# A change to a kernel

A Trainium2 kernel in raw Bass. Each change is traced through the code before it is run; then its result is given, and at the end why.

## The inputs

The reference program's inputs, by name, type and shape:

~~~text
x: float32 [8, 128, 16, 16]
L0_conv_Wq: float32 [128, 128]
L0_conv_bq: float32 [128]
L0_conv_Wk: float32 [128, 128]
L0_conv_bk: float32 [128]
L0_conv_Wv: float32 [128, 128]
L0_conv_bv: float32 [128]
L1_conv_w_in: float32 [256, 128]
L1_conv_b_in: float32 [256]
L1_conv_dw_w: float32 [224, 1, 7, 7]
L1_conv_dw_b: float32 [224]
L1_conv_pw0_w: float32 [64, 32]
L1_conv_pw0_b: float32 [64]
L1_conv_pw1_w: float32 [128, 64]
L1_conv_pw1_b: float32 [128]
L1_conv_w_out: float32 [128, 128]
L1_conv_b_out: float32 [128]
~~~

## The kernel

This version passes the check below. Parts that the changes do not touch are left out, as marked.

~~~python
from contextlib import ExitStack
# ... lines 2 to 58 stand in the diff
        out[name] = (at, at + n)
        at += n
# ... lines 61 to 66 stand in the diff
            return ctx.enter_context(nc.sbuf_tensor(name, shape, dt))
        def sem(name):
            return ctx.enter_context(nc.semaphore(name))
        x_sb = sb("x_sb", [C, B, H, W])
        x1 = sb("x1", [C, B, H, W])
        x1n = sb("x1n", [C, B, HW])
# ... lines 73 to 143 stand in the diff
        mean2 = sb("mean2", [C, B])
# ... lines 145 to 151 stand in the diff
        unread = bank[5]
        def ecol(name, rows=C):
            a, b = E_COL[name]
            return e_sb[0:rows, a:b]
        def lcol(name, rows=C):
            a, b = L_COL[name]
# ... lines 158 to 164 stand in the diff
        normed_done, qk_ps, v_ps, q_done, k_done, v_done = (
            sem("normed_done"), sem("qk_ps"), sem("v_ps"), sem("q_done"), sem("k_done"), sem("v_done"))
        score_ps, score_done, exp_done, pnorm_done = sem("score_ps"), sem("score_done"), sem("exp_done"), sem("pnorm_done")
        pT_ps, pT_done, o_ps = sem("pT_ps"), sem("pT_done"), sem("o_ps")
        ysum_done, mean2_ps, v2_done, var2_ps = sem("ysum_done"), sem("mean2_ps"), sem("v2_done"), sem("var2_ps")
# ... lines 170 to 233 stand in the diff
            for k in range(NCH):
# ... lines 235 to 268 stand in the diff
                             x1[:, first:end].rearrange("c b h w -> c b (h w)")).then_inc(stored, 16)
            sp.wait_ge(stored, 16 * 4)
        @block.gpsimd
        def _(pool):
            for n, k in enumerate(POOL_CHUNKS):
                im, half = slice(k * IPC, (k + 1) * IPC), slice(n * IPC, (n + 1) * IPC)
                pool.wait_ge(x_in[k], 16)
                xs = x_sb[:, im].rearrange("p b h w -> p (b h w)").rearrange("p (n s) -> p n s", s=2)
                nc.gpsimd.tensor_tensor(pairs[:, half], xs[:, :, 0], xs[:, :, 1], ALU.add).then_inc(pairs_done, 1)
                pool.wait_ge(pairs_done, n + 1)
# ... lines 279 to 321 stand in the diff
            for k in range(NCH):
# ... lines 323 to 338 stand in the diff
            act.wait_ge(gavg_in, 16)
            nc.scalar.activation(warm[:, 0:1], g_sb[:, 0:1], ACT.Sqrt)
            act.wait_ge(early_in, 16)
            act.wait_ge(var_ps, 1)
            nc.scalar.activation(std[:, :], psV[:, 0:B], ACT.Sqrt, bias=ecol("eps")).then_inc(std_done, 1)
            nc.scalar.activation(warm[:, 1:2], g_sb[:, 0:1], ACT.Exp)
            act.wait_ge(qk_ps, 1)
            nc.scalar.activation(q_sb[:, :], psQ[:, 0:C], ACT.Identity, bias=ecol("bq")).then_inc(q_done, 1)
            act.wait_ge(score_done, 1)
            nc.scalar.activation(probs[:, :], score[:, :], ACT.Exp, bias=nmax[:, :], accum_out=rsum[:, :]
                                 ).then_inc(exp_done, 1)
# ... lines 350 to 362 stand in the diff
            act.wait_ge(affine_done, 1)
            for b in ACT_IMAGES:
                if b // IPC in POOL_RESIDUAL:
# ... lines 366 to 409 stand in the diff
                               ).then_inc(y_done[0], 1)
        @block.vector
        def _(dve):
            steps = [0]
            def mark(ins):
                steps[0] += 1
                ins.then_inc(dve_step, 1)
                return steps[0]
            def link(ins):
                dve.wait_ge(dve_step, mark(ins))
            for k in range(NCH):
                dve.wait_ge(x_in[k], 16)
                for b in range(k * IPC, (k + 1) * IPC):
                    nc.vector.bn_stats(st[:, b, :], x_sb[:, b, :, :].rearrange("p h w -> p (h w)")
                                       ).then_inc(stats_done, 1)
            def column_sums(k):
                im = slice(k * IPC, (k + 1) * IPC)
                return nc.vector.tensor_reduce(
                    colsum[:, im], x_sb[:, im].rearrange("p b h (v s) -> p b h v s", s=S), AX_X, ALU.add)
# ... lines 429 to 431 left out
            link(nc.vector.tensor_tensor(dev[:, :, :], st[:, :, 1:6:3],
                                         psM[:, 0:B].unsqueeze(2).to_broadcast([C, B, 2]), ALU.subtract))
            link(nc.vector.tensor_tensor(dev2[:, :, :], dev[:, :, :], dev[:, :, :], ALU.mult))
            nc.vector.scalar_tensor_tensor(vpart[:, :, :], st[:, :, 2:6:3], 2.0 / HW, dev2[:, :, :],
                                           ALU.mult, ALU.add).then_inc(vpart_done, 1)
            dve.wait_ge(colsum_pool, len(POOL_CHUNKS))
            link(nc.vector.tensor_reduce(
                sums[:, 0, :, :], colsum[:, :, :, :].rearrange("p b (u s) v -> p (b u) v s", s=S), AX_X, ALU.add))
            def centre(half):
                return nc.vector.scalar_tensor_tensor(
                    centred[:, half, :, :], sums[:, half, :, :], 1.0 / H,
                    psM[:, 0:B].unsqueeze(2).to_broadcast([C, B, H]), ALU.mult, ALU.subtract)
            def normalise(half):
                nc.vector.tensor_tensor(normed[:, half, :, :], centred[:, half, :, :],
                                        a1[:, :].unsqueeze(2).to_broadcast([C, B, H]), ALU.mult
# ... lines 447 to 451 left out
            link(nc.vector.tensor_reduce(sums[:, 1, :, :], colsum[:, :, :, :], AX_X, ALU.add))
            dve.wait_ge(early_in, 16)
            dve.wait_ge(qk_ps, 2)
            nc.vector.tensor_scalar(k_sb[:, :], psK[:, 0:C], ecol("bk"), None, ALU.add).then_inc(k_done, 1)
            link(centre(1))
            dve.wait_ge(score_ps, 1)
            link(nc.vector.scalar_tensor_tensor(score[:, :], psS[:, 0:C], float(C) ** -0.5, ecol("offmask"),
                                                ALU.mult, ALU.add))
            nc.vector.tensor_reduce(nmax[:, :], score[:, :], AX_X, ALU.max, negate=True).then_inc(score_done, 1)
# ... lines 461 to 464 left out
            nc.vector.tensor_scalar(vbias[:, :], ecol("bv"), float(W), None, ALU.mult).then_inc(vbias_done, 1)
            dve.wait_ge(exp_done, 1)
            link(nc.vector.reciprocal(rinv[:, :], rsum[:, :]))
            nc.vector.tensor_scalar(pnorm[:, :], probs[:, :], rinv[:, :], None, ALU.mult).then_inc(pnorm_done, 1)
            link(nc.vector.tensor_tensor(mdiff[:, :], mdiff[:, :], mdiff[:, :], ALU.mult))
            nc.vector.scalar_tensor_tensor(m2[:, :], mdiff[:, :], HW / 4.0, m2[:, :], ALU.mult, ALU.add)
            link(nc.vector.scalar_tensor_tensor(rcen[:, :, :], msum[:, :].unsqueeze(2).to_broadcast([C, B, H]),
                                                -W / 2.0, sums[:, 1, :, :], ALU.mult, ALU.add))
            dve.wait_ge(pT_ps, 1)
            nc.vector.tensor_copy(pT[:, :], psP[:, 0:C]).then_inc(pT_done, 1)
            squared = mark(nc.vector.tensor_tensor(rcen[:, :, :], rcen[:, :, :], rcen[:, :, :], ALU.mult))
            dve.wait_ge(vbias_done, 1)
            xrow_there = mark(nc.vector.tensor_scalar(xrow[:, :, :], sums[:, 1, :, :], 1.0 / W, vbias[:, :],
                                                      ALU.mult, ALU.add))
            dve.wait_ge(dve_step, squared)
            rsq_there = mark(nc.vector.tensor_reduce(rsq[:, :], rcen[:, :, :], AX_X, ALU.add))
            dve.wait_ge(o_ps, 1)
            dve.wait_ge(dve_step, xrow_there)
            yrow_there = mark(nc.vector.scalar_tensor_tensor(
                yrow[:, :, :].rearrange("p b h -> p (b h)"), psO[:, 0:C], float(W),
                xrow[:, :, :].rearrange("p b h -> p (b h)"), ALU.mult, ALU.add))
            dve.wait_ge(dve_step, rsq_there)
            within_there = mark(nc.vector.scalar_tensor_tensor(within[:, :], rsq[:, :], -1.0 / W, m2[:, :],
                                                               ALU.mult, ALU.add))
            dve.wait_ge(dve_step, yrow_there)
            nc.vector.tensor_reduce(ysum[:, :], yrow[:, :, :], AX_X, ALU.add).then_inc(ysum_done, 1)
            nc.vector.tensor_scalar(o_sb[:, :, :].rearrange("p b h -> p (b h)"), psO[:, 0:C], ecol("bv"),
                                    float(W), ALU.add, ALU.mult).then_inc(o_done, 1)
            dve.wait_ge(dve_step, within_there)
            nc.vector.tensor_scalar(within[:, :], within[:, :], 0.0, None, ALU.max)
            dve.wait_ge(o_done, 1)
            def residual(k):
                im = slice(k * IPC, (k + 1) * IPC)
                return nc.vector.tensor_tensor(
                    x1[:, im].rearrange("p b h w -> p (b h) w"), x_sb[:, im].rearrange("p b h w -> p (b h) w"),
                    o_sb[:, im].rearrange("p b h -> p (b h)").unsqueeze(2).to_broadcast([C, IPC * H, W]), ALU.add)
            dve.wait_ge(mean2_ps, 1)
            link(nc.vector.scalar_tensor_tensor(yd[:, :, :], psM[:, 0:B].unsqueeze(2).to_broadcast([C, B, H]),
                                                -8.0 / (GN * H), yrow[:, :, :], ALU.mult, ALU.add))
            link(nc.vector.tensor_tensor(yd2[:, :, :], yd[:, :, :], yd[:, :, :], ALU.mult))
            link(nc.vector.tensor_reduce(yq[:, :], yd2[:, :, :], AX_X, ALU.add))
            nc.vector.scalar_tensor_tensor(v2[:, :], yq[:, :], float(W), within[:, :], ALU.mult, ALU.add
                                           ).then_inc(v2_done, 1)
            nc.vector.tensor_scalar(mean2[:, :], psM[:, 0:B], 8.0 / (GN * H), None, ALU.mult)
# ... lines 509 to 511 left out
            for b in range(B):
                if b // IPC in POOL_RESIDUAL:
                    dve.wait_ge(x1_pool, POOL_RESIDUAL.index(b // IPC) + 1)
                if b not in ACT_IMAGES:
                    nc.vector.tensor_scalar(x1n[:, b, :], x1[:, b, :, :].rearrange("p h w -> p (h w)"),
                                            mean2[:, b:b + 1], a2[:, b:b + 1], ALU.subtract, ALU.mult
                                            ).then_inc(x1n_dve, 1)
# ... lines 519 to 565 stand in the diff
                    ecol("pw1_b"), image(dw[2], b), ALU.add, ALU.mult).then_inc(h2_done, 1)
            dve.wait_ge(x1_biased, NCH)
            for b in range(B // 2, B):
                dve.wait_ge(out_ps, b + 1)
                nc.vector.tensor_tensor(x1[:, b], x1[:, b], last_out(b), ALU.add).then_inc(y_done[1], 1)
        @block.tensor
        def _(pe):
            mm = nc.tensor.matmul
            gavg = g_sb[:, :]
            def keep_warm(n):
                for _ in range(n):
                    mm(unread[:, 0:C], gavg, gavg, start=True, stop=True)
# ... lines 578 to 580 left out
            mm(psM[:, 0:B], gavg, st[:, :, 1], start=True, stop=False)
            mm(psM[:, 0:B], gavg, st[:, :, 4], start=False, stop=True).then_inc(mean_ps, 1)
            keep_warm(WARM[1])
            pe.wait_ge(vpart_done, 1)
            mm(psV[:, 0:B], gavg, vpart[:, :, 0], start=True, stop=False)
            mm(psV[:, 0:B], gavg, vpart[:, :, 1], start=False, stop=True).then_inc(var_ps, 1)
# ... lines 587 to 589 left out
            mm(psQ[:, 0:C], ecol("wq"), normed[:, 0, :, :], start=True, stop=True).then_inc(qk_ps, 1)
            mm(psK[:, 0:C], ecol("wk"), normed[:, 0, :, :], start=True, stop=True).then_inc(qk_ps, 1)
            pe.wait_ge(q_done, 1)
            pe.wait_ge(k_done, 1)
            mm(psS[:, 0:C], q_sb[:, :], k_sb[:, :], start=True, stop=True).then_inc(score_ps, 1)
            keep_warm(WARM[3])
            pe.wait_ge(normed_done, 2)
            mm(psVt[:, 0:C], normed[:, 1, :, :], ecol("wv"), start=True, stop=True).then_inc(v_ps, 1)
            keep_warm(WARM[4])
            pe.wait_ge(pnorm_done, 1)
            nc.tensor.transpose(psP[:, 0:C], pnorm[:, :], ecol("ident")).then_inc(pT_ps, 1)
            pe.wait_ge(pT_done, 1)
            pe.wait_ge(v_done, 1)
            mm(psO[:, 0:C], v_sb[:, :], pT[:, :], start=True, stop=True).then_inc(o_ps, 1)
            keep_warm(WARM[5])
            pe.wait_ge(ysum_done, 1)
            mm(psM[:, 0:B], gavg, ysum[:, :], start=True, stop=True).then_inc(mean2_ps, 1)
            keep_warm(WARM[6])
            pe.wait_ge(v2_done, 1)
            mm(psV[:, 0:B], gavg, v2[:, :], start=True, stop=True).then_inc(var2_ps, 1)
            keep_warm(WARM[7])
            pe.wait_ge(late_in, 16)
            for b in range(IPC):
                pe.wait_ge(x1n_dve, b + 1)
                ins = mm(bank[0][:, b * HW:(b + 1) * HW], lcol("w_in")[:, 0:C], x1n[:, b, :], start=True, stop=True)
            ins.then_inc(inA_ps, 1)
            for k in range(1, NCH):
                pe.wait_ge(x1n_dve, x1n_need[k][0])
                pe.wait_ge(x1n_act, x1n_need[k][1])
                mm(bank[k][:, :], lcol("w_in")[:, 0:C], x1n[:, k * IPC:(k + 1) * IPC, :], start=True, stop=True
                   ).then_inc(inA_ps, 1)
# ... lines 621 to 651 stand in the diff
                   start=True, stop=False)
            for b in range(B):
                pe.wait_ge(h2_done, b + 1)
                mm(last_out(b), lcol("w_out"), image(dw[2], b), start=(b >= B // 2),
                   stop=(b >= B // 2 or b % IPC == IPC - 1)).then_inc(out_ps, 1)
def kernel(**inputs):
    import numpy as np
    import concourse.bacc as bacc
    from concourse.bass_utils import run_bass_kernel_spmd
    a = {k: np.ascontiguousarray(v) for k, v in inputs.items()}
    L0 = {k[8:]: v for k, v in a.items() if k.startswith("L0_conv_")}
    L1 = {k[8:]: v for k, v in a.items() if k.startswith("L1_conv_")}
    p = np.arange(C)
    same_group = (p[:, None] // GN == p[None, :] // GN)
    same_image = (p[:, None] // H == p[None, :] // H)
    early = np.zeros((C, E_N), np.float32)
    late = np.zeros((C, L_N), np.float32)
# ... lines 669 to 702 stand in the diff
    out = nc.dram_tensor("out_0", (B, C, H, W), F32, kind="ExternalOutput").ap()
    build(nc, *args, out)
    r = run_bass_kernel_spmd(nc, [{f"in_{n}": v for n, v in arrays.items()}], core_ids=[0])
    return r.results[0]["out_0"]
~~~

## The check

Each version is built for the chip and then run in the instruction-level simulator with its race detector on. The run must end, and the outputs must be finite and agree with the reference within bounds. A version can fail by a data race, a semaphore race, a deadlock, NaN or inf, wrong values, a read of memory that it has not written, or a refusal by the build. The simulator fills memory that was never written with NaN and refuses most reads of bytes that still belong to an earlier tile.

## Change 1, to the kernel above

~~~diff
--- before.py
+++ after.py
@@ -2,57 +2,45 @@
 import concourse.bass as bass
 from concourse import mybir
 F32 = mybir.dt.float32
-F32R = mybir.dt.float32r
 ALU = mybir.AluOpType
 ACT = mybir.ActivationFunctionType
 AX_X = mybir.AxisListType.X
 C = 128
 B, H, W = 8, 16, 16
 HW = H * W
-NTOK = B * HW
 S = 4
 GN = 4
 K = 7
 PAD = K // 2
-GC = C // H
-PITCH = W + PAD
-ROW = 160
 BW = B * W
 CH = 512
-NCH = NTOK // CH
+NCH = 4
 IPC = CH // HW
-QUAD = 4
 EPS = 1e-5
+OFF_BLOCK = -1e30
 POOL_CHUNKS = (0, 1, 3)
-POOL_RESIDUAL_AT = 3
 POOL_RESIDUAL = (1, 2, 3)
 ACT_IMAGES = (3, 5, 7)
 WARM = (6, 2, 6, 5, 2, 3, 3, 5)
-DVE_BLOCKS = [(0, c) for c in range(5, GC)] + [(3, c) for c in range(6)]
-POOL_BLOCKS = [(q, c) for q in (1, 2) for c in range(GC)]
-ACT_BLOCKS = [(0, c) for c in range(5)] + [(3, c) for c in range(6, GC)] + [(q, c) for q in (4, 5) for c in range(GC)]
-ACT_HEAD = 5
-COUT = 16
-H0_TWICE_AT = 9
-H0_HI_AT, PW0_AFTER, P0_AT, H1_HI_AT = 6, 14, 15, 17
-ROWS = IPC * H + (IPC - 1) * PAD
-STACK = PAD + (ROWS + 2 * PAD) * PITCH
-OFF_BLOCK = -1e30
 DIMS = (C // 4, C // 2, C)
-DVE_CH = 32
-DVE_AT = DIMS[2] - DVE_CH
-MOVED_BY_DVE = (0, 1)
-ACCS = 2
-PARTS = ((0, 0, 4, 0, 32), (1, 0, 4, 0, 64), (1, 32, 4, 1, 0), (2, 0, DVE_AT // GC, 1, 32))
-GROUPS = [(part, j) for part in PARTS for j in range(part[2])]
-G0 = [[part[0] for part, _ in GROUPS].index(s) for s in range(3)]
-NGR = [[part[0] for part, _ in GROUPS].count(s) for s in range(3)]
-NG = sum(NGR)
-NQ = NG // QUAD
-EARLY = [("wq", C), ("wk", C), ("wv", C), ("ident", C), ("offmask", C), ("blk", GC),
+T = 4
+CPT = C // (T * H)
+SIDE = C // T
+GCH = T * CPT
+RCH = T * GCH
+ROUNDS = [(s, n) for s in range(3) for n in range(DIMS[s] // RCH)]
+NR = len(ROUNDS)
+NG = NR * T
+SETS = 8 // T
+TAP_ORDER = (3, 0, 1, 2, 4, 5, 6)
+ROUNDS_OF = [[r for r, (s, _) in enumerate(ROUNDS) if s == st] for st in range(3)]
+PW0_AFTER = 4
+H0_AFTER = 3
+POOL_BACK = 4
+EARLY = [("wq", C), ("wk", C), ("wv", C), ("ident", C), ("offmask", C),
          ("bq", 1), ("bk", 1), ("bv", 1), ("b_inA", 1), ("b_inB", 1), ("pw0_b", 1), ("pw1_b", 1),
          ("b_out", 1), ("eps", 1), ("dw_b", NG)]
-LATE = [("dve_taps", K * K), ("dve_bias", 1), ("w_in", 2 * C), ("pw0", DIMS[1]), ("pw1", C), ("w_out", C)]
+LATE = [("w_in", 2 * C), ("pw0", DIMS[1]), ("pw1", C), ("w_out", C)]
 def columns(layout):
     at, out = 0, {}
     for name, n in layout:
@@ -61,6 +49,10 @@
     return out, at
 E_COL, E_N = columns(EARLY)
 L_COL, L_N = columns(LATE)
+def in_place(n, j, i, c):
+    return n * RCH + j + T * (CPT * i + c)
+def out_place(n, i, j, c):
+    return n * RCH + i + T * (CPT * j + c)
 def build(nc, x, gavg, early, late, taps, out):
     with ExitStack() as ctx:
         def sb(name, shape, dt=F32):
@@ -73,71 +65,47 @@
         g_sb = sb("g_sb", [C, C])
         e_sb = sb("e_sb", [C, E_N])
         l_sb = sb("l_sb", [C, L_N])
-        taps_sb = sb("taps_sb", [C, NG, K, H])
-        toep = sb("toep", [C, NG, K, GC, H])
-        abcA = sb("abcA", [C, H, ROW])
-        abcB = sb("abcB", [C, H, ROW])
-        cin = sb("cin", [C, NG, ROW])
-        cout = x1n[:, :, :].rearrange("p b n -> p (b n)").rearrange("p (g n) -> p g n", n=BW)
-        dw = [sb("dw0", [C, H, BW]),
-              x_sb[:, :, :, :].rearrange("p b h w -> p (b h w)").rearrange("p (h n) -> p h n", h=H),
-              sb("dw2", [C, H, BW])]
-        abcU = sb("abcU", [C, NCH, STACK])
-        stack = sb("stack", [C, STACK])
-        acc = sb("acc", [C, ACCS, ROWS, W])
-        summed = sb("summed", [C, IPC, HW])
-        p0 = abcA[:, :, :].rearrange("p h r -> p (h r)")[0:DIMS[1], 0:NTOK].rearrange("p (k h n) -> p k h n", k=NCH, h=H)
-        dwU = abcU[:, :, :].rearrange("p k n -> p (k n)")[:, 0:NTOK].rearrange(
-            "p (b h w) -> p b h w", b=B, h=H)
-        parts = sb("parts", [C, H, BW], F32R)
-        parts0 = parts[:, :, :].rearrange("p h n -> p (h n)").rearrange("p (k n) -> p k n", k=NCH)
-        pw0_parts = sb("pw0_parts", [C, DIMS[1]], F32R)
-        pw1_hi, pw1_lo = (sb(n, [2 * DIMS[1], C], F32R) for n in ("pw1_hi", "pw1_lo"))
-        room = [[t[:, :, :].rearrange("p h n -> p (h n)"), 0] for t in (dw[0], dw[2])]
-        def tmp(*shape):
-            n = 1
-            for d in shape:
-                n *= d
-            r = next(r for r in room if r[1] + n <= NTOK)
-            at, r[1] = r[1], r[1] + n
-            names = "abc"[:len(shape)]
-            dims = {m: d for m, d in zip(names, shape)}
-            return r[0][:, at:at + n].rearrange(f"p ({' '.join(names)}) -> p {' '.join(names)}", **dims)
+        toep = sb("toep", [C, NR, T, K, SIDE])
+        abcA = sb("abcA", [C, H, BW])
+        abcB = sb("abcB", [C, H, BW])
+        cin = sb("cin", [C, NG, BW])
+        cout = sb("cout", [C, NG, BW])
+        dw = [sb("dw0", [C, H, BW]), sb("dw1", [C, H, BW]), sb("dw2", [C, H, BW])]
         st = sb("st", [C, B, 6])
-        colsum = tmp(B, H, S)
-        sums = tmp(2, B, H)
-        pairs = tmp(len(POOL_CHUNKS) * IPC, HW // 2)
+        colsum = sb("colsum", [C, B, H, S])
+        sums = sb("sums", [C, 2, B, H])
+        pairs = sb("pairs", [C, len(POOL_CHUNKS) * IPC, HW // 2])
         dev = sb("dev", [C, B, 2])
         dev2 = sb("dev2", [C, B, 2])
         vpart = sb("vpart", [C, B, 2])
         std = sb("std", [C, B])
         warm = sb("warm", [C, 3])
         a1 = sb("a1", [C, B])
-        centred = tmp(2, B, H)
-        normed = tmp(2, B, H)
-        q_sb = tmp(C)
-        k_sb = tmp(C)
-        v_sb = tmp(C)
-        score = tmp(C)
+        centred = sb("centred", [C, 2, B, H])
+        normed = sb("normed", [C, 2, B, H])
+        q_sb = sb("q_sb", [C, C])
+        k_sb = sb("k_sb", [C, C])
+        v_sb = sb("v_sb", [C, C])
+        score = sb("score", [C, C])
         nmax = sb("nmax", [C, 1])
-        probs = tmp(C)
+        probs = sb("probs", [C, C])
         rsum = sb("rsum", [C, 1])
         rinv = sb("rinv", [C, 1])
-        pnorm = tmp(C)
-        pT = tmp(C)
-        o_sb = tmp(B, H)
+        pnorm = sb("pnorm", [C, C])
+        pT = sb("pT", [C, C])
+        o_sb = sb("o_sb", [C, B, H])
         mdiff = sb("mdiff", [C, B])
         msum = sb("msum", [C, B])
         m2 = sb("m2", [C, B])
-        rcen = tmp(B, H)
+        rcen = sb("rcen", [C, B, H])
         rsq = sb("rsq", [C, B])
         within = sb("within", [C, B])
         vbias = sb("vbias", [C, 1])
-        xrow = tmp(B, H)
-        yrow = tmp(B, H)
+        xrow = sb("xrow", [C, B, H])
+        yrow = sb("yrow", [C, B, H])
         ysum = sb("ysum", [C, B])
-        yd = tmp(B, H)
-        yd2 = tmp(B, H)
+        yd = sb("yd", [C, B, H])
+        yd2 = sb("yd2", [C, B, H])
         yq = sb("yq", [C, B])
         v2 = sb("v2", [C, B])
         std2 = sb("std2", [C, B])
@@ -145,7 +113,6 @@
         a2 = sb("a2", [C, B])
         b2 = sb("b2", [C, B])
         bank = [ctx.enter_context(nc.psum_tensor(f"bank{i}", [C, CH], F32)) for i in range(8)]
-        conv_bank = [bank[4], bank[5], bank[6]]
         psM, psV = bank[6], bank[7]
         psQ, psK, psVt, psS = bank[0], bank[1], bank[2], bank[3]
         psP, psO = bank[4], bank[0]
@@ -158,7 +125,7 @@
             return l_sb[0:rows, a:b]
         x_in = [sem(f"x_in{i}") for i in range(NCH)]
         gavg_in, early_in, late_in = sem("gavg_in"), sem("early_in"), sem("late_in")
-        taps_in = [sem(f"taps_in{i}") for i in range(3)]
+        taps_in = [sem(f"taps_in{r}") for r in range(NR)]
         pairs_done, colsum_pool = sem("pairs_done"), sem("colsum_pool")
         stats_done, mean_ps, vpart_done, var_ps = sem("stats_done"), sem("mean_ps"), sem("vpart_done"), sem("var_ps")
         std_done, std2_done = sem("std_done"), sem("std2_done")
@@ -170,64 +137,62 @@
         affine_done, vbias_done = sem("affine_done"), sem("vbias_done")
         x1n_dve, x1n_act = sem("x1n_dve"), sem("x1n_act")
         inA_ps, inB_ps, inA_done, inB_done = sem("inA_ps"), sem("inB_ps"), sem("inA_done"), sem("inB_done")
-        toep_dve, toep_pool, toep_act = sem("toep_dve"), sem("toep_pool"), sem("toep_act")
-        inU_done, stack_in, tap_step, stack_done, stack_back = (
-            sem("inU_done"), sem("stack_in"), sem("tap_step"), sem("stack_done"), sem("stack_back"))
-        moved_dve, moved_act = sem("moved_dve"), sem("moved_act")
-        h0_twice = [sem("h0_twice_01"), sem("h0_twice_23")]
-        p0_done, h1_hi_done, h1_lo_done = sem("p0_done"), sem("h1_hi_done"), sem("h1_lo_done")
-        pw_hi_done, pw_lo_done = sem("pw_hi_done"), sem("pw_lo_done")
-        h0_hi_done, h0_lo_done = sem("h0_hi_done"), sem("h0_lo_done")
-        o_done, x1_pool, x1_biased = sem("o_done"), sem("x1_pool"), sem("x1_biased")
         cin_in = [sem(f"cin_in{g}") for g in range(NG)]
-        conv_ps, conv_done = sem("conv_ps"), sem("conv_done")
-        dw_in = [sem(f"dw_in{i}") for i in range(3)]
+        conv_ps, conv_act, conv_dve = sem("conv_ps"), sem("conv_act"), sem("conv_dve")
+        dw_in = [sem(f"dw_in{r}") for r in range(NR)]
+        dw_in_act = sem("dw_in_act")
         h0_done, pw0_ps, h1_done, pw1_ps, h2_done, out_ps = (
             sem("h0_done"), sem("pw0_ps"), sem("h1_done"), sem("pw1_ps"), sem("h2_done"), sem("out_ps"))
+        o_done, x1_pool, x1_biased = sem("o_done"), sem("x1_pool"), sem("x1_biased")
         y_done = [sem("y_act"), sem("y_dve")]
         stored = sem("stored")
         dve_step = sem("dve_step")
-        pads_done = sem("pads_done")
         x1n_need = []
         for k in range(NCH):
             upto = range((k + 1) * IPC)
             x1n_need.append((len([b for b in upto if b not in ACT_IMAGES]), len([b for b in upto if b in ACT_IMAGES])))
-        def inner(t):
-            return t[:, :, PAD:PAD + B * PITCH].rearrange("p h (b s) -> p b h s", s=PITCH)[:, :, :, 0:W]
         def pair(t, k):
             return t[:, :, k * IPC * W:(k + 1) * IPC * W]
-        def channels(tile, first, g):
-            (_, _, n, _, _), j = GROUPS[g]
-            return tile[first + j:first + j + n * (GC - 1) + 1:n, :, :]
-        def send_back(queue, g):
-            stage, first = GROUPS[g][0][0:2]
-            queue.dma_start(channels(dw[stage], first, g), cout[:, g % COUT, :]).then_inc(dw_in[stage], 16)
         def image(t, b):
             return t[:, :, b * W:(b + 1) * W]
+        def by_image(t, k):
+            return pair(t, k).rearrange("p h (b w) -> p b h w", w=W)
         def last_out(b):
             i, at = ((4 + b // IPC, b % IPC * HW) if b < B // 2 else ((6, 7, 0, 1)[b - B // 2], 0))
             return bank[i][:, at:at + HW].rearrange("p (h w) -> p h w", h=H)
-        def move_back(copy, k, done):
-            copy(pair(dw[2][DVE_AT:C], k).rearrange("p h (b w) -> p b h w", w=W),
-                 dwU[DVE_AT:C, k * IPC:(k + 1) * IPC]).then_inc(done, 1)
-        def parts_of(k, s):
-            return parts0[:, k].rearrange("p (h n) -> p h n", h=H) if s == 0 else pair(parts, k)
-        def take_first_bits(k, s):
-            return nc.scalar.copy(parts_of(k, s)[0:DIMS[s]], pair(dw[s][0:DIMS[s]], k))
-        def take_last_bits(k, s):
-            return nc.gpsimd.tensor_tensor(parts_of(k, s)[DIMS[s]:2 * DIMS[s]], pair(dw[s][0:DIMS[s]], k),
-                                           parts_of(k, s)[0:DIMS[s]].bitcast(F32), ALU.subtract)
-        def cout_free(eng, g):
-            if g >= COUT:
-                s = GROUPS[g - COUT][0][0]
-                eng.wait_ge(dw_in[s], 16 * NGR[s])
-        def wait_matrices(eng, q):
-            for blocks, done in ((DVE_BLOCKS, toep_dve), (POOL_BLOCKS, toep_pool), (ACT_BLOCKS, toep_act)):
-                if any(b[0] == q for b in blocks):
-                    eng.wait_ge(done, 1 + max(i for i, b in enumerate(blocks) if b[0] == q))
-        def matrices_at(q, c):
-            at = slice(q * QUAD, (q + 1) * QUAD)
-            return toep[:, at, :, c, :], taps_sb[:, at], ecol("blk")[:, c:c + 1]
+        def pw0_bank(k):
+            return bank[4 + k]
+        def turn(r):
+            return r + (r > PW0_AFTER)
+        def conv_bank(r, i):
+            return bank[turn(r) % SETS * T + i]
+        ACT_BANKS, DVE_BANKS = range(T // 2), range(T // 2, T)
+        PER = T // 2
+        def source(r, j):
+            s, n = ROUNDS[r]
+            tile, first = ((abcA, DIMS[0]), (abcA, 2 * DIMS[0]), (abcB, 0))[s]
+            at = first + in_place(n, j, 0, 0)
+            return tile[at:at + T * (GCH - 1) + 1:T]
+        def target(r, i):
+            s, n = ROUNDS[r]
+            at = out_place(n, i, 0, 0)
+            return dw[s][at:at + T * (GCH - 1) + 1:T]
+        def wait_evicted(eng, r, i):
+            if i in ACT_BANKS:
+                eng.wait_ge(conv_act, r * PER + i + 1)
+            else:
+                eng.wait_ge(conv_dve, r * PER + i - PER + 1)
+        def send_back(eng, r, i, done):
+            wait_evicted(eng, r, i)
+            eng.dma_start(target(r, i), cout[:, r * T + i, :]).then_inc(done, 16)
+        def wait_back(eng, s):
+            for r in ROUNDS_OF[s]:
+                eng.wait_ge(dw_in[r], 16 * (T if r < NR - 1 else PER))
+            if s == 2:
+                eng.wait_ge(dw_in_act, 16 * PER)
+        def conv_bias(r, i):
+            at = E_COL["dw_b"][0] + r * T + i
+            return e_sb[:, at:at + 1]
         block = ctx.enter_context(nc.Block())
         @block.sync
         def _(sp):
@@ -235,34 +200,18 @@
                 sp.dma_start(x_sb[:, k * IPC:(k + 1) * IPC, :, :].rearrange("c b h w -> c b (h w)"),
                              x[k * IPC:(k + 1) * IPC].rearrange("b c h w -> c b (h w)")).then_inc(x_in[k], 16)
             sp.dma_start(e_sb[:, :], early).then_inc(early_in, 16)
-            for s in range(3):
-                sp.dma_start(taps_sb[:, G0[s]:G0[s] + NGR[s]], taps[:, G0[s]:G0[s] + NGR[s]]).then_inc(taps_in[s], 16)
             sp.dma_start(l_sb[:, :], late).then_inc(late_in, 16)
-            sp.wait_ge(pads_done, 1)
-            def send_stack(k):
-                sp.wait_ge(inU_done, k + 1)
-                sp.dma_start(stack[k:k + NCH * (DVE_CH - 1) + 1:NCH, :], abcU[DVE_AT:C, k, :]).then_inc(stack_in, 16)
-            for k in range(NCH - 1):
-                send_stack(k)
-            for g in range(NG):
-                tile, first = GROUPS[g][0][3:5]
-                sp.wait_ge((inA_done, inB_done)[tile], NCH)
-                sp.dma_start(cin[:, g, :], channels((abcA, abcB)[tile], first, g)).then_inc(cin_in[g], 16)
-                if g == 0:
-                    send_stack(NCH - 1)
-            for g in range(G0[1], NG):
-                if g == NG - 2:
-                    sp.wait_ge(stack_done, 1)
-                    sp.dma_start(dwU[DVE_AT:C].rearrange("p b h w -> p (b h w)"),
-                                 summed[:, :, :].rearrange("p b n -> p (b n)")).then_inc(stack_back, 16)
-                sp.wait_ge(conv_done, g + 1)
-                send_back(sp, g)
-                if g - H0_TWICE_AT in range(NCH // 2):
-                    n = g - H0_TWICE_AT
-                    sp.wait_ge(h0_lo_done, 2 * n + 2)
-                    sp.dma_start(parts0[C // 2:C, 2 * n:2 * n + 2].bitcast(F32),
-                                 parts0[0:C // 2, 2 * n:2 * n + 2].bitcast(F32)
-                                 ).then_inc(h0_twice[n], 16)
+            for r in range(NR):
+                sp.dma_start(toep[:, r], taps[:, r]).then_inc(taps_in[r], 16)
+            for r in range(NR):
+                sp.wait_ge(inA_done if ROUNDS[r][0] < 2 else inB_done, NCH)
+                for j in range(T):
+                    sp.dma_start(cin[:, r * T + j, :], source(r, j)).then_inc(cin_in[r * T + j], 16)
+            for r in range(POOL_BACK, NR - 1):
+                for i in range(T):
+                    send_back(sp, r, i, dw_in[r])
+            for i in ACT_BANKS:
+                send_back(sp, NR - 1, i, dw_in[NR - 1])
             for first, end, done, n in [(0, 2, 0, 1), (2, 4, 0, 2), (4, 6, 1, 2), (6, 8, 1, 4)]:
                 sp.wait_ge(y_done[done], n)
                 sp.dma_start(out[first:end].rearrange("b c h w -> c b (h w)"),
@@ -279,43 +228,14 @@
                 ps = pairs[:, half].rearrange("p b n -> p (b n)").rearrange("p (n s) -> p n s", s=2)
                 nc.gpsimd.tensor_tensor(colsum[:, im].rearrange("p b h v -> p (b h v)"), ps[:, :, 0], ps[:, :, 1],
                                         ALU.add).then_inc(colsum_pool, 1)
-            nc.gpsimd.memset(abcA[:, :, :], 0.0)
-            nc.gpsimd.memset(abcB[:, :, :], 0.0)
-            nc.gpsimd.memset(abcU[:, :, :], 0.0).then_inc(pads_done, 1)
+            pool.wait_ge(o_done, 1)
+            for k in POOL_RESIDUAL:
+                im = slice(k * IPC, (k + 1) * IPC)
+                nc.gpsimd.tensor_tensor(
+                    x1[:, im].rearrange("p b h w -> p (b h) w"), x_sb[:, im].rearrange("p b h w -> p (b h) w"),
+                    o_sb[:, im].rearrange("p b h -> p (b h)").unsqueeze(2).to_broadcast([C, IPC * H, W]),
+                    ALU.add).then_inc(x1_pool, 1)
             pool.wait_ge(early_in, 16)
-            for n, (q, c) in enumerate(POOL_BLOCKS):
-                if n == POOL_RESIDUAL_AT:
-                    pool.wait_ge(o_done, 1)
-                    for k in POOL_RESIDUAL:
-                        im = slice(k * IPC, (k + 1) * IPC)
-                        nc.gpsimd.tensor_tensor(
-                            x1[:, im].rearrange("p b h w -> p (b h) w"), x_sb[:, im].rearrange("p b h w -> p (b h) w"),
-                            o_sb[:, im].rearrange("p b h -> p (b h)").unsqueeze(2).to_broadcast([C, IPC * H, W]),
-                            ALU.add).then_inc(x1_pool, 1)
-                pool.wait_ge(taps_in[1], 16)
-                block_at, taps_at, mask = matrices_at(q, c)
-                nc.gpsimd.tensor_scalar(block_at, taps_at, mask, 1.0, ALU.mult, ALU.mult).then_inc(toep_pool, 1)
-            pool.wait_ge(pw_hi_done, 2)
-            pool.wait_ge(toep_pool, len(POOL_BLOCKS))
-            nc.gpsimd.tensor_tensor(pw0_parts[C // 2:C, :], lcol("pw0", C // 2), pw0_parts[0:C // 2, :].bitcast(F32),
-                                    ALU.subtract).then_inc(pw_lo_done, 1)
-            pool.wait_ge(pw_lo_done, 1)
-            nc.gpsimd.tensor_tensor(pw1_lo[:, :], lcol("pw1"), pw1_hi[:, :].bitcast(F32), ALU.subtract
-                                    ).then_inc(pw_lo_done, 1)
-            for g in range(G0[1]):
-                pool.wait_ge(conv_done, g + 1)
-                send_back(pool, g)
-            pool.wait_ge(dw_in[0], 16 * NGR[0])
-            pool.wait_ge(inA_done, NCH)
-            for k in range(NCH):
-                at = pair(dw[0][0:DIMS[0]], k).rearrange("p h (b w) -> p b h w", w=W)
-                nc.gpsimd.tensor_tensor(at, inner(abcA)[0:DIMS[0], k * IPC:(k + 1) * IPC], at, ALU.mult
-                                        ).then_inc(h0_done, 1)
-            pool.wait_ge(h0_done, NCH)
-            for k in range(NCH):
-                pool.wait_ge(h0_hi_done, k + 1)
-                take_last_bits(k, 0).then_inc(h0_lo_done, 1)
-            pool.wait_ge(h0_lo_done, NCH)
             pool.wait_ge(x1n_dve, B - len(ACT_IMAGES))
             pool.wait_ge(x1n_act, len(ACT_IMAGES))
             pool.wait_ge(x1_pool, len(POOL_RESIDUAL))
@@ -323,16 +243,9 @@
                 im = slice(k * IPC, (k + 1) * IPC)
                 nc.gpsimd.tensor_scalar(x1[:, im], x1[:, im], ecol("b_out"), 1.0, ALU.add, ALU.mult
                                         ).then_inc(x1_biased, 1)
-            pool.wait_ge(x1_biased, NCH)
-            pool.wait_ge(dw_in[1], 16 * NGR[1])
-            for k in range(NCH):
-                pool.wait_ge(p0_done, k + 1)
-                at = pair(dw[1][0:DIMS[1]], k)
-                nc.gpsimd.tensor_tensor(at, p0[:, k], at, ALU.mult).then_inc(h1_done, 1)
-            pool.wait_ge(h1_done, NCH)
-            for k in range(NCH):
-                pool.wait_ge(h1_hi_done, k + 1)
-                take_last_bits(k, 1).then_inc(h1_lo_done, 1)
+            for r in range(POOL_BACK):
+                for i in range(T):
+                    send_back(pool, r, i, dw_in[r])
         @block.scalar
         def _(act):
             act.dma_start(g_sb[:, :], gavg).then_inc(gavg_in, 16)
@@ -350,13 +263,6 @@
             act.wait_ge(v_ps, 1)
             nc.scalar.copy(v_sb[:, :], psVt[:, 0:C]).then_inc(v_done, 1)
             nc.scalar.activation(warm[:, 2:3], g_sb[:, 0:1], ACT.Sqrt)
-            act.wait_ge(taps_in[2], 16)
-            todo = list(ACT_BLOCKS)
-            def next_matrices():
-                block_at, taps_at, mask = matrices_at(*todo.pop(0))
-                nc.scalar.activation(block_at, taps_at, ACT.Copy, scale=mask).then_inc(toep_act, 1)
-            for _ in range(ACT_HEAD):
-                next_matrices()
             act.wait_ge(var2_ps, 1)
             nc.scalar.activation(std2[:, :], psV[:, 0:B], ACT.Sqrt, bias=ecol("eps"), scale=8.0 / (GN * HW)
                                  ).then_inc(std2_done, 1)
@@ -366,44 +272,21 @@
                     act.wait_ge(x1_pool, POOL_RESIDUAL.index(b // IPC) + 1)
                 nc.scalar.activation(x1n[:, b, :], x1[:, b, :, :].rearrange("p h w -> p (h w)"), ACT.Identity,
                                      bias=b2[:, b:b + 1], scale=a2[:, b:b + 1]).then_inc(x1n_act, 1)
-            act.wait_ge(pads_done, 1)
             for k in range(NCH):
                 act.wait_ge(inA_ps, k + 1)
-                nc.scalar.activation(inner(abcA)[0:DVE_AT, k * IPC:(k + 1) * IPC],
-                                     bank[k][0:DVE_AT, :].rearrange("p (b h w) -> p b h w", b=IPC, h=H),
-                                     ACT.Identity, bias=ecol("b_inA", DVE_AT)).then_inc(inA_done, 1)
+                nc.scalar.activation(by_image(abcA, k), bank[k][:, :].rearrange("p (b h w) -> p b h w", b=IPC, h=H),
+                                     ACT.Identity, bias=ecol("b_inA")).then_inc(inA_done, 1)
             for k in range(NCH):
                 act.wait_ge(inB_ps, k + 1)
-                nc.scalar.activation(inner(abcB)[:, k * IPC:(k + 1) * IPC],
-                                     bank[4 + k][:, :].rearrange("p (b h w) -> p b h w", b=IPC, h=H),
+                nc.scalar.activation(by_image(abcB, k), bank[4 + k][:, :].rearrange("p (b h w) -> p b h w", b=IPC, h=H),
                                      ACT.Identity, bias=ecol("b_inB")).then_inc(inB_done, 1)
-            nc.scalar.copy(pw0_parts[0:C // 2, :], lcol("pw0", C // 2)).then_inc(pw_hi_done, 1)
-            nc.scalar.copy(pw1_hi[:, :], lcol("pw1")).then_inc(pw_hi_done, 1)
-            act.wait_ge(inB_ps, NCH)
-            for g in range(NG):
-                cout_free(act, g)
-                act.wait_ge(conv_ps, g + 1)
-                nc.scalar.activation(cout[:, g % COUT, :], conv_bank[g % 3][:, 0:BW], ACT.Identity,
-                                     bias=ecol("dw_b")[:, g:g + 1]).then_inc(conv_done, 1)
-                if todo:
-                    next_matrices()
-                if g - H0_HI_AT in range(NCH):
-                    k = g - H0_HI_AT
-                    act.wait_ge(h0_done, k + 1)
-                    take_first_bits(k, 0).then_inc(h0_hi_done, 1)
-                if g - P0_AT in range(NCH // 2):
-                    for k in (2 * (g - P0_AT), 2 * (g - P0_AT) + 1):
-                        act.wait_ge(pw0_ps, k + 1)
-                        nc.scalar.activation(p0[:, k], bank[k][0:DIMS[1], :].rearrange("p (h n) -> p h n", h=H),
-                                             ACT.Identity, bias=ecol("pw0_b", DIMS[1])).then_inc(p0_done, 1)
-                if g - H1_HI_AT in range(NCH):
-                    k = g - H1_HI_AT
-                    act.wait_ge(h1_done, k + 1)
-                    take_first_bits(k, 1).then_inc(h1_hi_done, 1)
-            act.wait_ge(stack_back, 16)
-            for k in range(NCH):
-                if k not in MOVED_BY_DVE:
-                    move_back(nc.scalar.copy, k, moved_act)
+            for r in range(NR):
+                for i in ACT_BANKS:
+                    act.wait_ge(conv_ps, r * T + i + 1)
+                    nc.scalar.activation(cout[:, r * T + i, :], conv_bank(r, i)[:, 0:BW], ACT.Identity,
+                                         bias=conv_bias(r, i)).then_inc(conv_act, 1)
+            for i in DVE_BANKS:
+                send_back(act, NR - 1, i, dw_in_act)
             for k in range(NCH // 2):
                 act.wait_ge(out_ps, (k + 1) * IPC)
                 nc.scalar.copy(x1[:, k * IPC:(k + 1) * IPC].rearrange("p b h w -> p (b h w)"), bank[4 + k][:, :]
@@ -519,47 +402,31 @@
                 if b == 0:
                     nc.vector.scalar_tensor_tensor(b2[:, :], psM[:, 0:B], -8.0 / (GN * H), a2[:, :],
                                                    ALU.mult, ALU.mult).then_inc(affine_done, 1)
-            dve.wait_ge(pads_done, 1)
             for k in range(NCH):
                 dve.wait_ge(inA_ps, k + 1)
-                at = abcU[DVE_AT:C, k, PAD + PAD * PITCH:PAD + PAD * PITCH + W]
-                at = bass.AP(at.tensor, at.offset, [at.ap[0], [(H + PAD) * PITCH, IPC], [PITCH, H], [1, W]])
-                nc.vector.tensor_scalar(at, bank[k][DVE_AT:C, :].rearrange("p (b h w) -> p b h w", b=IPC, h=H),
-                                        ecol("b_inA")[DVE_AT:C], None, ALU.add).then_inc(inU_done, 1)
-            for q, c in DVE_BLOCKS:
-                dve.wait_ge(taps_in[0 if q == 0 else 2], 16)
-                block_at, taps_at, mask = matrices_at(q, c)
-                nc.vector.tensor_scalar(block_at, taps_at, mask, None, ALU.mult).then_inc(toep_dve, 1)
-            dve.wait_ge(late_in, 16)
-            dve.wait_ge(stack_in, NCH * 16)
-            for n in range(K * K):
-                at = stack[:, n // K * PITCH + n % K:n // K * PITCH + n % K + 1]
-                src = bass.AP(at.tensor, at.offset, [at.ap[0], [PITCH, ROWS], [1, W]])
-                dst = acc[:, n % ACCS, :, :]
-                tap = lcol("dve_taps")[:, n:n + 1]
-                if n == 0:
-                    ins = nc.vector.tensor_scalar(dst, src, tap, lcol("dve_bias"), ALU.mult, ALU.add)
-                elif n < ACCS:
-                    ins = nc.vector.tensor_scalar(dst, src, tap, None, ALU.mult)
-                else:
-                    if (n - ACCS) % (ACCS - 1) == 0:
-                        dve.wait_ge(tap_step, n - 1)
-                    ins = nc.vector.scalar_tensor_tensor(dst, src, tap, dst, ALU.mult, ALU.add)
-                ins.then_inc(tap_step, 1)
-            dve.wait_ge(tap_step, K * K)
-            halves = []
-            for n in range(ACCS):
-                at = acc[:, n, 0, :]
-                halves.append(bass.AP(at.tensor, at.offset, [at.ap[0], [(H + PAD) * W, IPC], [1, HW]]))
-            nc.vector.tensor_tensor(summed[:, :, :], halves[0], halves[1], ALU.add).then_inc(stack_done, 1)
-            dve.wait_ge(stack_back, 16)
-            for k in MOVED_BY_DVE:
-                move_back(nc.vector.tensor_copy, k, moved_dve)
-            dve.wait_ge(dw_in[2], 16 * NGR[2])
-            dve.wait_ge(moved_dve, len(MOVED_BY_DVE))
+            def evict(r):
+                for i in DVE_BANKS:
+                    dve.wait_ge(conv_ps, r * T + i + 1)
+                    nc.vector.tensor_scalar(cout[:, r * T + i, :], conv_bank(r, i)[:, 0:BW], conv_bias(r, i), None,
+                                            ALU.add).then_inc(conv_dve, 1)
+            for r in range(NR):
+                evict(r)
+                if r == H0_AFTER:
+                    dve.wait_ge(inA_done, NCH)
+                    wait_back(dve, 0)
+                    for k in range(NCH):
+                        at = pair(dw[0][0:DIMS[0]], k)
+                        nc.vector.tensor_tensor(at, pair(abcA[0:DIMS[0]], k), at, ALU.mult).then_inc(h0_done, 1)
+                if r == PW0_AFTER:
+                    wait_back(dve, 1)
+                    for k in range(NCH):
+                        dve.wait_ge(pw0_ps, k + 1)
+                        at = pair(dw[1][0:DIMS[1]], k)
+                        nc.vector.scalar_tensor_tensor(
+                            at, pw0_bank(k)[0:DIMS[1], :].rearrange("p (h n) -> p h n", h=H), ecol("pw0_b", DIMS[1]),
+                            at, ALU.add, ALU.mult).then_inc(h1_done, 1)
+            wait_back(dve, 2)
             for b in range(B):
-                if b // IPC not in MOVED_BY_DVE:
-                    dve.wait_ge(moved_act, NCH - len(MOVED_BY_DVE))
                 dve.wait_ge(pw1_ps, b // IPC + 1)
                 nc.vector.scalar_tensor_tensor(
                     image(dw[2], b), image(bank[b // IPC][:, :].rearrange("p (h n) -> p h n", h=H), b % IPC),
@@ -621,31 +488,47 @@
             for k in range(NCH):
                 mm(bank[4 + k][:, :], lcol("w_in")[:, C:2 * C], x1n[:, k * IPC:(k + 1) * IPC, :],
                    start=True, stop=True).then_inc(inB_ps, 1)
-            for g in range(NG):
-                pe.wait_ge(cin_in[g], 16)
-                if g % QUAD == 0:
-                    wait_matrices(pe, g // QUAD)
-                if g < 3:
-                    pe.wait_ge(inB_done, g + 1)
-                else:
-                    pe.wait_ge(conv_done, g - 2)
-                for kx in range(K):
-                    rows = cin[:, g, 0:ROW - ROW % PITCH].rearrange("p (b s) -> p b s", s=PITCH)
-                    src = bass.AP(rows.tensor, rows.offset + kx, [rows.ap[0], [PITCH, B], [1, W]])
-                    last = mm(conv_bank[g % 3][:, 0:BW], toep[:, g, kx, :, :], src,
-                              start=(kx == 0), stop=(kx == K - 1))
-                last.then_inc(conv_ps, 1)
-                if g == PW0_AFTER:
-                    pe.wait_ge(pw_lo_done, 2)
+            for r in range(NR):
+                pe.wait_ge(taps_in[r], 16)
+                for j in range(T):
+                    pe.wait_ge(cin_in[r * T + j], 16)
+                if r == 0:
+                    pe.wait_ge(inA_done, NCH)
+                elif r == 1:
+                    pe.wait_ge(inB_done, NCH)
+                if turn(r) - SETS == PW0_AFTER + 1:
+                    pe.wait_ge(h1_done, NCH)
+                elif r >= SETS:
+                    freed = r - SETS + (r == PW0_AFTER + 1)
+                    wait_evicted(pe, freed, ACT_BANKS[-1])
+                    wait_evicted(pe, freed, DVE_BANKS[-1])
+                for kx in TAP_ORDER:
+                    lo, hi = max(0, PAD - kx), min(W, W + PAD - kx)
+                    for j in range(T):
+                        for i in range(T):
+                            rows = slice(i * SIDE, (i + 1) * SIDE)
+                            src = cin[rows, r * T + j, :].rearrange("p (b w) -> p b w", w=W)[:, :, lo + kx - PAD:hi + kx - PAD]
+                            dst = conv_bank(r, i)[j * SIDE:(j + 1) * SIDE, 0:BW].rearrange("p (b w) -> p b w", w=W)[:, :, lo:hi]
+                            ins = mm(dst, toep[rows, r, j, kx, :], src, start=(kx == TAP_ORDER[0]),
+                                     stop=(kx == TAP_ORDER[-1]))
+                            if kx == TAP_ORDER[-1] and j == T - 1:
+                                ins.then_inc(conv_ps, 1)
+                if r == PW0_AFTER:
+                    wait_evicted(pe, r - 1, ACT_BANKS[-1])
+                    wait_evicted(pe, r - 1, DVE_BANKS[-1])
                     for k in range(NCH):
-                        pe.wait_ge(h0_twice[k // 2], 16)
-                        mm(bank[k][0:DIMS[1], :], pw0_parts[:, :], parts0[:, k], start=True, stop=True
-                           ).then_inc(pw0_ps, 1)
-            for k in range(NCH):
-                pe.wait_ge(h1_lo_done, k + 1)
-                mm(bank[k][:, :], pw1_lo[:, :], pair(parts, k), start=True, stop=False)
-                mm(bank[k][:, :], pw1_hi[:, :], pair(parts, k), start=False, stop=True).then_inc(pw1_ps, 1)
-            pe.wait_ge(conv_done, NG)
+                        pe.wait_ge(h0_done, k + 1)
+                        mm(pw0_bank(k)[0:DIMS[1], :], lcol("pw0", DIMS[0]), pair(dw[0][0:DIMS[0]], k),
+                           start=True, stop=True).then_inc(pw0_ps, 1)
+            for k in range(NCH):
+                if k == 0:
+                    wait_evicted(pe, NR - 2, ACT_BANKS[-1])
+                    wait_evicted(pe, NR - 2, DVE_BANKS[-1])
+                pe.wait_ge(h1_done, k + 1)
+                mm(bank[k][:, :], lcol("pw1", DIMS[1]), pair(dw[1][0:DIMS[1]], k), start=True, stop=True
+                   ).then_inc(pw1_ps, 1)
+            wait_evicted(pe, NR - 1, ACT_BANKS[-1])
+            wait_evicted(pe, NR - 1, DVE_BANKS[-1])
             pe.wait_ge(x1_biased, NCH)
             for k in range(NCH // 2):
                 mm(bank[4 + k][:, :], ecol("ident"), x1[:, k * IPC:(k + 1) * IPC].rearrange("p b h w -> p (b h w)"),
@@ -669,34 +552,38 @@
     def put(pack, cols, name, block):
         lo, hi = cols[name]
         pack[:block.shape[0], lo:lo + block.shape[1]] = block
+    back = [np.zeros(d, np.int64) for d in DIMS]
+    taps = np.zeros((T, CPT, H, NR, T, K, CPT, H), np.float32)
+    first = np.cumsum((0,) + DIMS)
+    for r, (s, n) in enumerate(ROUNDS):
+        for i in range(T):
+            for j in range(T):
+                for c in range(CPT):
+                    chan = in_place(n, j, i, c)
+                    back[s][out_place(n, i, j, c)] = chan
+                    w = L1["dw_w"][first[s] + chan, 0]
+                    rows = slice(j * SIDE + c * H, j * SIDE + (c + 1) * H)
+                    early[rows, E_COL["dw_b"][0] + r * T + i] = L1["dw_b"][first[s] + chan]
+                    for row_out in range(H):
+                        for row_in in range(max(0, row_out - PAD), min(H, row_out + PAD + 1)):
+                            taps[i, c, row_in, r, j, :, c, row_out] = w[row_in - row_out + PAD]
+    taps = taps.reshape(C, NR, T, K, SIDE)
+    in_order = np.concatenate([back[0], np.arange(DIMS[0], 2 * C)])
+    w_in, b_in = L1["w_in"][in_order], L1["b_in"][in_order]
+    pw0_w, pw0_b = L1["pw0_w"][back[1]][:, back[0]], L1["pw0_b"][back[1]]
+    pw1_w, pw1_b = L1["pw1_w"][back[2]][:, back[1]], L1["pw1_b"][back[2]]
+    w_out = L1["w_out"][:, back[2]]
     gavg = np.where(same_group, np.float32(1 / 8), np.float32(0))
     put(early, E_COL, "eps", np.full((C, 1), EPS, np.float32))
     put(early, E_COL, "ident", np.eye(C, dtype=np.float32))
     put(early, E_COL, "offmask", np.where(same_image, np.float32(0), np.float32(OFF_BLOCK)))
-    put(early, E_COL, "blk", (p[:, None] // H == np.arange(GC)[None, :]).astype(np.float32))
-    in_order = np.concatenate([np.arange(0, DVE_AT), np.arange(2 * C - DVE_CH, 2 * C),
-                               np.arange(DVE_AT, 2 * C - DVE_CH)])
-    w_in, b_in = L1["w_in"][in_order], L1["b_in"][in_order]
     for name, w in (("wq", L0["Wq"]), ("wk", L0["Wk"]), ("wv", L0["Wv"])):
         put(early, E_COL, name, w.T)
     for name, v in (("bq", L0["bq"]), ("bk", L0["bk"]), ("bv", L0["bv"]), ("b_inA", b_in[:C]),
-                    ("b_inB", b_in[C:]), ("pw0_b", L1["pw0_b"]), ("pw1_b", L1["pw1_b"]),
-                    ("b_out", L1["b_out"])):
+                    ("b_inB", b_in[C:]), ("pw0_b", pw0_b), ("pw1_b", pw1_b), ("b_out", L1["b_out"])):
         put(early, E_COL, name, v[:, None])
-    for name, w in (("w_in", w_in), ("pw0", np.concatenate([L1["pw0_w"]] * 2, axis=1)), ("pw1", np.concatenate([L1["pw1_w"]] * 2, axis=1)), ("w_out", L1["w_out"])):
+    for name, w in (("w_in", w_in), ("pw0", pw0_w), ("pw1", pw1_w), ("w_out", w_out)):
         put(late, L_COL, name, w.T)
-    lo = E_COL["dw_b"][0]
-    taps = np.zeros((GC, H, NG, K, H), np.float32)
-    for g, ((stage, first, n, _, _), j) in enumerate(GROUPS):
-        chan = sum(DIMS[:stage]) + first + j + n * np.arange(GC)
-        early[:, lo + g] = np.repeat(L1["dw_b"][chan], H)
-        for row_out in range(H):
-            for row_in in range(max(0, row_out - PAD), min(H, row_out + PAD + 1)):
-                taps[:, row_in, g, :, row_out] = L1["dw_w"][chan, 0, row_in - row_out + PAD, :]
-    taps = taps.reshape(C, NG, K, H)
-    first = sum(DIMS[:2]) + DVE_AT
-    put(late, L_COL, "dve_taps", np.repeat(L1["dw_w"][first:first + DVE_CH, 0].reshape(DVE_CH, K * K), NCH, axis=0))
-    put(late, L_COL, "dve_bias", np.repeat(L1["dw_b"][first:first + DVE_CH, None], NCH, axis=0))
     arrays = {"x": a["x"], "gavg": gavg, "early": early, "late": late, "taps": taps}
     nc = bacc.Bacc("TRN2", target_bir_lowering=False, num_devices=1)
     args = [nc.dram_tensor(f"in_{n}", v.shape, F32, kind="ExternalInput").ap() for n, v in arrays.items()]
~~~

### Trace

1. Hunks in order.
- Constants: T=4, CPT=128/64=2, SIDE=32, GCH=8, RCH=32; ROUNDS has 1+2+4=7 entries, NG=28, SETS=2. EARLY loses "blk", LATE loses the DVE taps.
- in_place and out_place are new channel maps.
- Buffers: aliased tmp, cout and dw[1] give way to tiles of their own.
- Semaphores: taps_in per round, conv_act/conv_dve, dw_in per round, dw_in_act.
- Helpers: conv_bank, pw0_bank, source, target, wait_evicted, send_back, wait_back.
- SP: taps into toep, cin loads, send-back of rounds 4, 5 and half of 6. Pool: residual, bias, send-back of rounds 0..3. ACT: input evictions, half the conv evictions, two DMAs. DVE: the other half, plus h0, h1 and h2.
- PE: 32x32 tiled convolution, plain F32 pw0 and pw1. Host: taps, permutations, biases.

2. Names and space. Do surviving printed lines still use a removed name (GC, NTOK, PITCH, F32R, QUAD)? The build and kernel bodies printed after the change use C, H, W, B, HW, BW, IPC, NCH, T and DIMS, all defined. Space: x_sb, x1, x1n 24576 bytes; toep 7*4*7*32*4=25088; abcA/abcB 16384; cin and cout 28672; dw 24576; the small tiles about 20 KiB. That is near 140 KB, far below 208 KiB. Semaphores: 28 cin_in, 7 taps_in, 7 dw_in and some sixty others, below the 256 on the core, of which some are reserved.

3. Channel maps. source(0,0) is `tile[at:at+T*(GCH-1)+1:T]` with tile abcA and at=32: partitions 32,36,...,60, eight channels of 16 rows filling cin's 128 partitions. Entry m=2i+c lies at rows 32i+16c+h, matching in_place j+4(2i+c). Middle, r=2 (s=1,n=1), j=3: at=64+32+3=99, ending at 127. Last, r=6 (s=2,n=3), j=3: at=99 in abcB, ending at 127. In bounds.
The host fills `taps[i, c, row_in, r, j, :, c, row_out]`, so partition is 32i+16c+row_in and column 16c+row_out: a [32,32] block. The output lies in bank i at partitions 32j+16c+row_out; cout entry 2j+c goes to target position n*32+i+4(2j+c), which is out_place. The dw_b rows 32j+16c and column r*T+i agree. `first[s] + chan` uses cumsum 0,32,96,224, right for stages of 32, 64 and 128.

4. Do the permuted channels meet their gates? dw[0] position p holds channel back[0][p]; `in_order` begins with back[0], so abcA[0:32] has the same order. pw0 rows use back[1] and columns back[0]; pw1 uses back[2] and back[1]; w_out columns use back[2]. pw0_b and pw1_b follow. All products pair equal channels.

5. Taps and accumulation. kx=3 gives lo=0, hi=16, so the start=True matmul covers all 128 columns of its bank and quadrant. kx=0: lo=3, hi=16, source columns 0:13. kx=6: lo=0, hi=13, source 3:16. Out-of-image columns are simply omitted, so no pad needs zeros. Could one group's start clear another? The Trainium skill's PSUM page makes the zero region bank times written quadrants; each (i,j) owns bank i, quadrant j, so no clear reaches a neighbour. Row blocks are zero outside the image by the host loop.

6. Row tiles. The same page warns that different row tiles must not write one bank concurrently. Here `rows = slice(i*SIDE, ...)` and `conv_bank(r, i)` share i, so row tile i writes only bank i of the set. Operands start at 0/32/64/96, as do outputs, and the tensor-engine page allows those positions. Both operands take the same rows, so partitions match. How the builder assigns the tile position without an argument is not printed.

7. Bank reuse. turn: 0,1,2,3,4,6,7. Sets: r=0 banks 0-3, r=1 4-7, r=2 0-3, r=3 4-7, r=4 0-3, pw0 4-7, r=5 0-3, r=6 4-7.
- r=0 waits inA_done 4, r=1 inB_done 4: the input results have been read.
- r=2: freed 0. r=3: freed 1. r=4: freed 2.
- pw0 waits for round 3's evictions.
- r=5: turn-2=4, not 5, so freed=3+1=4, the true last user.
- r=6: 7-2=5 equals PW0_AFTER+1, so h1_done 4: DVE has read pw0.
- pw1 in banks 0-3 waits for round 5; the ident matmuls in 4,5 wait for round 6.
- last_out(6), (7) in banks 0,1 follow h2_done 7 and 8, beyond the h2 reads of those banks.
Each reuse has a wait on the last reader.

8. conv_ps. Increments come at kx=6, j=3, for i=0..3 in turn. Count r*4+i+1 thus says bank i is complete in all quadrants, since matmuls complete in program order per the tensor-engine page. ACT reading bank 0 while PE finishes bank 1 touches different banks. wait_evicted for DVE i=3, r=6: conv_dve 12+3-2+1=14, the total of 7*2. ACT i=1: 14 too.

9. Send-back counts. Rounds 0..3 from Pool and 4,5 from SP each post 4*16 on dw_in[r]; round 6 posts 2*16 from SP and 2*16 on dw_in_act. wait_back asks 64, and 32 plus 32. Only full totals are awaited, so several DMAs on one semaphore cannot satisfy a wait early. cin_in has one DMA each; PE waits all four per round. taps_in too.

10. Could the engines close a cycle? DVE evicts 0..3, then awaits dw_in[0], sent by Pool after its x1 work, which needs x1n only, done earlier. PE issues round 4 (needs round 2 evicted), then pw0 needs h0 and round 3 evicted: both precede evict(4) on DVE. DVE evict(4) needs round 4 matmuls, already issued. h1 needs pw0_ps and dw_in[1], dw_in[2] from Pool. PE round 5 needs evict(4); round 6 needs h1, which precedes evict(5) on DVE. SP loads all cin before its first send-back and waits only inA/inB. ACT's closing DMAs wait conv_dve 13 and 14, which DVE reaches before wait_back(2). No cycle.

11. Removed waits. pads_done guarded memsets that are gone. Old cout aliased x1n and dw[1] aliased x_sb; both now own tiles, and cout has NG=28 slots, each written once, so cout_free is unneeded. Attention temporaries lived in dw[0]/dw[2]; now separate, so early send-backs overwrite nothing. The Pool bias of x1 still waits x1n_dve 5, x1n_act 3 and x1_pool 3; chunk 0's residual is in omitted lines, unaltered.

12. Operands. h0's inputs abcA[0:32] and dw[0][0:32] both start in quadrant 0. h1 and h2 take one PSUM input each. Pool touches no PSUM. pw0: lhsT [32,64], rhs [32,16,32], out [64,512]. pw1: K=64, out [128,512]; h2's "(h n)" view slices n by image, agreeing with the pair order. late_in and early_in are awaited by their readers.

13. No fault found. The riskiest access is round 6's write of banks 4-7 after pw0, closed by `pe.wait_ge(h1_done, NCH)`; next is the tiled matmul, closed by bank i belonging to row tile i alone. What remains is the builder's treatment of 32x32 F32 tiles. The forecast is a pass.

Verdict before the run: it passes the check (chance of passing: 88 in 100).

### Result

The version passed the check. It also gave the right result on a Trainium2 chip.

## Why change 1 passed

A near version failed with a semaphore race:

~~~text
SemaphoreRace: SP (I-101) increments semaphore 180:dw_in2 from 64 to 80 and is not ordered after Pool (I-1400)'s wait for it >= 64, which can be met by Pool (I-180) (incremented it to 16), Pool (I-182) (incremented it to 32), Pool (I-184) (incremented it to 48), Pool (I-186) (incremented it to 64) and also by Pool (I-182) (incremented it to 32), Pool (I-184) (incremented it to 48), Pool (I-186) (incremented it to 64) and this update: on hardware the wait may pass after either.
~~~

From that version to this one (the hunks that bear on the fault; 2 others are left out):

~~~diff
--- before.py
+++ after.py
@@ -140,5 +140,6 @@
         cin_in = [sem(f"cin_in{g}") for g in range(NG)]
         conv_ps, conv_act, conv_dve = sem("conv_ps"), sem("conv_act"), sem("conv_dve")
-        dw_in = [sem(f"dw_in{i}") for i in range(3)]
+        dw_in = [sem(f"dw_in{r}") for r in range(NR)]
+        dw_in_act = sem("dw_in_act")
         h0_done, pw0_ps, h1_done, pw1_ps, h2_done, out_ps = (
             sem("h0_done"), sem("pw0_ps"), sem("h1_done"), sem("pw1_ps"), sem("h2_done"), sem("out_ps"))
@@ -180,11 +183,15 @@
             else:
                 eng.wait_ge(conv_dve, r * PER + i - PER + 1)
-        def send_back(eng, r, i):
+        def send_back(eng, r, i, done):
             wait_evicted(eng, r, i)
-            eng.dma_start(target(r, i), cout[:, r * T + i, :]).then_inc(dw_in[ROUNDS[r][0]], 16)
+            eng.dma_start(target(r, i), cout[:, r * T + i, :]).then_inc(done, 16)
+        def wait_back(eng, s):
+            for r in ROUNDS_OF[s]:
+                eng.wait_ge(dw_in[r], 16 * (T if r < NR - 1 else PER))
+            if s == 2:
+                eng.wait_ge(dw_in_act, 16 * PER)
         def conv_bias(r, i):
             at = E_COL["dw_b"][0] + r * T + i
             return e_sb[:, at:at + 1]
-        BACK = [16 * T * len(ROUNDS_OF[s]) for s in range(3)]
         block = ctx.enter_context(nc.Block())
         @block.sync
@@ -203,7 +210,7 @@
             for r in range(POOL_BACK, NR - 1):
                 for i in range(T):
-                    send_back(sp, r, i)
+                    send_back(sp, r, i, dw_in[r])
             for i in ACT_BANKS:
-                send_back(sp, NR - 1, i)
+                send_back(sp, NR - 1, i, dw_in[NR - 1])
             for first, end, done, n in [(0, 2, 0, 1), (2, 4, 0, 2), (4, 6, 1, 2), (6, 8, 1, 4)]:
                 sp.wait_ge(y_done[done], n)
@@ -239,5 +246,5 @@
             for r in range(POOL_BACK):
                 for i in range(T):
-                    send_back(pool, r, i)
+                    send_back(pool, r, i, dw_in[r])
         @block.scalar
         def _(act):
@@ -280,5 +287,5 @@
                                          bias=conv_bias(r, i)).then_inc(conv_act, 1)
             for i in DVE_BANKS:
-                send_back(act, NR - 1, i)
+                send_back(act, NR - 1, i, dw_in_act)
             for k in range(NCH // 2):
                 act.wait_ge(out_ps, (k + 1) * IPC)
@@ -407,10 +414,10 @@
                 if r == H0_AFTER:
                     dve.wait_ge(inA_done, NCH)
-                    dve.wait_ge(dw_in[0], BACK[0])
+                    wait_back(dve, 0)
                     for k in range(NCH):
                         at = pair(dw[0][0:DIMS[0]], k)
                         nc.vector.tensor_tensor(at, pair(abcA[0:DIMS[0]], k), at, ALU.mult).then_inc(h0_done, 1)
                 if r == PW0_AFTER:
-                    dve.wait_ge(dw_in[1], BACK[1])
+                    wait_back(dve, 1)
                     for k in range(NCH):
                         dve.wait_ge(pw0_ps, k + 1)
@@ -419,5 +426,5 @@
                             at, pw0_bank(k)[0:DIMS[1], :].rearrange("p (h n) -> p h n", h=H), ecol("pw0_b", DIMS[1]),
                             at, ALU.add, ALU.mult).then_inc(h1_done, 1)
-            dve.wait_ge(dw_in[2], BACK[2])
+            wait_back(dve, 2)
             for b in range(B):
                 dve.wait_ge(pw1_ps, b // IPC + 1)
~~~

The place most likely to break is the count on `dw_in`. In the near version `dw_in` had one semaphore per stage, and `send_back` incremented `dw_in[ROUNDS[r][0]]`. Stage 2 covers rounds 3 to 6. Pool sends round 3 (`range(POOL_BACK)`, POOL_BACK=4), SP sends rounds 4, 5 and half of 6, and ACT sends the other half, so three queues fed `dw_in[2]`.

The message shows Pool's four DMAs taking it to 16, 32, 48 and 64, then SP's next one taking it to 80, unordered with a Pool wait for 64. Three Pool increments plus SP's also make 64, so the wait may pass with a Pool DMA unfinished. No printed Pool line waits on `dw_in`. That wait is likely added by the builder for the queue's own DMAs (4 × 16 = 64).

The rule comes from the message: different sets of increments must not be able to meet one wait. The skill's DMA page agrees that DMAs sharing a semaphore can fill each other's count.

Here `dw_in` is per round, and `dw_in_act` takes ACT's half of round 6. Each semaphore has one issuing queue: Pool for 0 to 3, SP for 4 to 6, ACT for `dw_in_act`. `wait_back` asks full totals: 64 for rounds 0 to 5, 32 for round 6 and 32 on `dw_in_act`.

The trace in hindsight. Step 9 bears on the deciding point. It recounts 64, and 32 plus 32, correctly, and argues that only full totals are awaited. It does not see that each semaphore now belongs to one issuing queue, which is what the near failure turned on; the Pool wait for 64 is not printed.

Step 10 is false where it says Pool's x1 work "needs x1n only": the printed waits there also include `o_done`, `early_in` and `x1_pool`. The finding of no cycle stands.

Step 6 left the builder's tile position for 32x32 matmuls open, and step 11 rested chunk 0's residual on omitted lines. The right result in the simulator and on the chip settles the first for this kernel, and the second as far as the output values go.

To carry over. When a change spreads one stage's DMAs over several issuing queues, list for each semaphore which queues increment it, and check that every wait, including one a queue may have for its own DMAs, can be met by only one set of increments.
